# A change to a kernel

A Trainium2 kernel in raw Bass. Each change is traced through the code before it is run; then its result is given, and at the end why.

## The inputs

The reference program's inputs, by name, type and shape:

~~~text
x: float32 [8, 100, 512]
ctx_2048: float32 [8, 361, 512]
L0_attn_proj_in_w: float32 [512, 512]
L0_attn_proj_in_b: float32 [512]
L0_attn_proj_out_w: float32 [512, 512]
L0_attn_proj_out_b: float32 [512]
L0_attn_A: float32 [512, 16]
L0_attn_B_w: float32 [16, 512]
L0_attn_C_w: float32 [512, 16]
L0_attn_D_param: float32 [512]
L0_xattn_ln_w: float32 [512]
L0_xattn_ln_b: float32 [512]
L0_xattn_wq: float32 [2048, 512]
L0_xattn_wq_scale: float32 []
L0_xattn_q_in_scale: float32 [512]
L0_xattn_wqx: float32 [2048, 512]
L0_xattn_wqx_scale: float32 []
L0_xattn_qx_in_scale: float32 [512]
L0_xattn_wk: float32 [1024, 512]
L0_xattn_wk_scale: float32 []
L0_xattn_k_in_scale: float32 [512]
L0_xattn_wv: float32 [1024, 512]
L0_xattn_wv_scale: float32 []
L0_xattn_v_in_scale: float32 [512]
L0_xattn_w_kv_x: float32 [2048, 512]
L0_xattn_qln_w: float32 [128]
L0_xattn_qln_b: float32 [128]
L0_xattn_kln_w: float32 [128]
L0_xattn_kln_b: float32 [128]
L0_xattn_qxln_w: float32 [128]
L0_xattn_qxln_b: float32 [128]
L0_xattn_kxln_w: float32 [128]
L0_xattn_kxln_b: float32 [128]
L0_xattn_wproj: float32 [512, 4096]
L0_xattn_proj_w_scale: float32 []
L0_xattn_proj_in_scale: float32 []
L0_xattn_proj_smooth: float32 [4096]
L0_ffn_w1: float32 [2048, 512]
L0_ffn_b1: float32 [2048]
L0_ffn_w2: float32 [512, 2048]
L0_ffn_b2: float32 [512]
L1_attn_wq: float32 [512, 3072]
L1_attn_wkv_a: float32 [512, 192]
L1_attn_wkv_b: float32 [128, 4096]
L1_attn_wo: float32 [2048, 512]
L1_xattn_q_w: float32 [512, 512]
L1_xattn_q_b: float32 [512]
L1_xattn_k_w: float32 [512, 512]
L1_xattn_k_b: float32 [512]
L1_xattn_v_w: float32 [512, 512]
L1_xattn_v_b: float32 [512]
L1_xattn_k_img_w: float32 [512, 512]
L1_xattn_k_img_b: float32 [512]
L1_xattn_v_img_w: float32 [512, 512]
L1_xattn_v_img_b: float32 [512]
L1_xattn_o_w: float32 [512, 512]
L1_xattn_o_b: float32 [512]
L1_xattn_norm_q_w: float32 [512]
L1_xattn_norm_k_w: float32 [512]
L1_xattn_norm_k_img_w: float32 [512]
L1_ffn_w_gate_up: float32 [4096, 512]
L1_ffn_w_proj: float32 [512, 2048]
~~~

## The kernel

This version passes the check below. Parts that the changes do not touch are left out, as marked.

~~~python
import numpy as np
import concourse.bass as bass
from concourse import mybir
from contextlib import ExitStack
F32 = mybir.dt.float32
BF16 = mybir.dt.bfloat16
F32R = mybir.dt.float32r
I16 = mybir.dt.int16
ACT = mybir.ActivationFunctionType
ALU = mybir.AluOpType
AX_X = mybir.AxisListType.X
P = 128
B, T, D = 8, 100, 512
N = B * T
C = D // P
HALF = N // 2
TC = 361
S = 16
# ... lines 19 to 21 left out
PARAM_WIDTHS = dict(
# ... lines 23 to 25 left out
    b1=16, b2=4, q_b=4, k_b=4, v_b=4, k_img_b=4, v_img_b=4, o_b=4, nq_w=4, nk_w=4, nki_w=4,
)
PARAM_AT, _at = {}, 0
for _name, _w in PARAM_WIDTHS.items():
# ... lines 30 to 42 left out
def layer_norm(nc, core, tag, src, dst, eps, affine=None, fetch=None):
    QUARTER = N // 4
    with ExitStack() as ctx:
# ... lines 46 to 73 left out
        def _(act):
# ... lines 75 to 81 left out
            if affine:
                for i, tok in enumerate(quarters):
                    act.wait_ge(scaled, i + 1)
                    for c in range(C):
                        act.activation(dst[:, c, tok], cen[:, c, tok], ACT.Identity,
                                       scale=core.param(affine[0], c), bias=core.param(affine[1], c))
# ... lines 88 to 100 left out
        self.core, self.src, self.dst, self.eps = core, src, dst, eps
# ... lines 102 to 161 left out
def mixer_stage(nc, core, a, fetch):
    X = core.X
    with ExitStack() as ctx:
# ... lines 165 to 273 left out
        def _(act):
# ... lines 275 to 279 left out
            for n, (h, c) in enumerate(groups):
                act.wait_ge(sem["xp_mm"], n + 1)
                act.activation(xp[:, c, cols(h)], core.bank[n][:, 0:HALF], ACT.Identity,
                               bias=core.param("proj_in_b", c)).then_inc(sem["xp_ready"], 1)
# ... lines 284 to 292 left out
        def _(dve):
            def y_half(h):
                for c in range(C):
                    dve.wait_ge(sem["y_mm"], C * h + c + 1)
                    dve.scalar_tensor_tensor(y[:, c, cols(h)], xp[:, c, cols(h)], core.param("D_param", c),
                                             core.bank[OUT_BANK[h][c]][:, 0:HALF], ALU.mult, ALU.add).then_inc(sem["y_ready"], 1)
            def out_half(h):
                for c in range(C):
# ... lines 301 to 304 left out
                    dve.scalar_tensor_tensor(res[:, c, :], core.bank[OUT_BANK[h][c]][:, 0:HALF], core.param("proj_out_b", c),
                                             X[:, c, cols(h)], ALU.add, ALU.add).then_inc(sem["out_res"], 1)
            dve.memset(power[:, :, 0, :], 1.0).then_inc(sem["power_step"], 1)
            for e, ap in core.eps.items():
# ... lines 309 to 329 left out
            for h in range(2):
                dve.wait_ge(sem["delta_mm"], h + 1)
                dve.scalar_tensor_tensor(delta[:, cols(h)], core.bank[h][:, 0:HALF], 0.0, d_abs[:, cols(h)],
                                         ALU.max, ALU.add).then_inc(sem["delta_ready"], 1)
# ... lines 334 to 348 left out
        def _(pool):
            pool.memset(moved[:, :], 0.0).then_inc(sem["zeros"], 1)
            for n, (h, l) in enumerate(lag_groups):
# ... lines 352 to 358 left out
                pool.tensor_tensor(out, out, by_batch(prod[:, n % 4, :])[:, :, 0:m],
                                   ALU.add).then_inc(sem["acc_ready"], 1)
            for n, (h, c) in enumerate(groups):
                pool.wait_ge(sem["out_res"], n + 1)
                pool.tensor_tensor(X[:, c, cols(h)], X[:, c, cols(h)], res[:, c, :],
                                   ALU.add).then_inc(sem["out_ready"], 1)
# ... lines 365 to 377 left out
def norm_quantise_stage(nc, core, a, xq, w_raw, w3, w_vi, w_vt, early_in, values, last_rows):
    X, psum, ctxT = core.X, core.psum, core.ctx
# ... lines 380 to 384 left out
    with ExitStack() as ctx:
# ... lines 386 to 392 left out
        S_ = {n: core.sem(f"nq_{n}") for n in (
            "mean_ready", "cen_ready", "sq_ready", "var_ready", "all_ready", "one_ready", "inv_ready", "lno_ready",
            "one_inv", "ratio", "in_recip", "gains", "scaled", "clip_done", "exponent", "magic", "summed", "quantised",
            "w_scaled", "w_hi", "w_rest", "w_mid", "w_lo", "v_mm", "v_out")}
# ... lines 397 to 449 left out
        def _(act):
            def scale_weights(k):
# ... lines 452 to 454 left out
                for kind, width in zip(KINDS, KIND_COLS):
                    last = act.activation(w_raw[:, k, at:at + width], w_raw[:, k, at:at + width], ACT.Copy,
                                          scale=core.param(kind, k))
# ... lines 458 to 499 left out
        def _(dve):
# ... lines 501 to 512 left out
            def quantise(j):
# ... lines 514 to 524 left out
                dve.tensor_tensor(t, y[:, r], m[:, r], ALU.add).then_inc(S_["summed"], 1)
# ... lines 526 to 562 left out
def grouped_attention(nc, core, a, xq, w_raw, w3, kv_raw, o_raw, abs_sums):
    X, psum, ctxT = core.X, core.psum, core.ctx
    R2 = TILES[2][1]
    with ExitStack() as ctx:
# ... lines 567 to 585 left out
        S_ = {n: core.sem(f"qa_{n}") for n in (
# ... lines 587 to 591 left out
            "s_mm", "max_done", "nm_ready", "exp_done", "rsum_ready", "prob_ready", "pt_mm",
            "pt_out_act", "pt_out_dve", "o_mm", "o_read", "y_clip", "y_exp", "y_magic", "y_sum",
            "catq_ready", "proj_mm", "proj_out")}
# ... lines 595 to 625 left out
        def _(pe):
# ... lines 627 to 661 left out
            def scores(n):
# ... lines 663 to 669 left out
                mm.then_inc(S_["s_mm"], 1)
# ... lines 671 to 689 left out
            def project_out(g, quad, c, u):
# ... lines 691 to 694 left out
                if not early(u, 1):
                    pe.wait_ge(S_["proj_out"], u)
# ... lines 697 to 700 left out
                mm.then_inc(S_["proj_mm"], 1)
# ... lines 702 to 723 left out
        def _(act):
            def turned_out(n):
                act.wait_ge(S_["tx_mm"], n + 1)
                act.activation(kxT[:, :], psum[:, 5, 0:TC], ACT.Identity, scale=core.param("kxln_w"),
                               bias=core.param("kxln_b")).then_inc(S_["tx_out"], 1)
                act.wait_ge(S_["tt_mm"], n + 1)
                act.activation(qT[:, 0:2, :], psum[:, 7, 0:2 * T].rearrange("p (h t) -> p h t", t=T), ACT.Identity,
                               scale=core.param("qln_w"), bias=core.param("qln_b"))
                act.activation(kT[:, :], psum[:, 7, 2 * T:3 * T], ACT.Identity,
                               scale=core.param("kln_w"), bias=core.param("kln_b"))
                act.activation(qT[:, 2:4, :], psum[:, 7, 3 * T:5 * T].rearrange("p (h t) -> p h t", t=T), ACT.Identity,
                               scale=core.param("qxln_w"), bias=core.param("qxln_b")).then_inc(S_["tt_out"], 1)
# ... lines 736 to 748 left out
            def scale_w(g, slot, k):
# ... lines 750 to 752 left out
                for kind, width in zip(KINDS, KIND_COLS):
                    last = act.activation(w_raw[:, k, at:at + width], w_raw[:, k, at:at + width], ACT.Copy,
                                          scale=core.param(kind, k))
# ... lines 756 to 794 left out
        def _(dve):
# ... lines 796 to 802 left out
            def split_o(g, c):
                if c == 0:
                    dve.wait_ge(S_["o_in"], g * 16 + 16)
                if not early(g, 1):
                    dve.wait_ge(S_["proj_mm"], (g - 1) * B + 5 + c)
# ... lines 808 to 812 left out
            def token_stats(b, n):
# ... lines 814 to 817 left out
                dve.tensor_scalar(v[:, b % 2, :], psum[0:T, 2, 384:512], core.param("wv_scale")[0:T], None, ALU.mult)
# ... lines 819 to 844 left out
            def maxima(n):
                dve.wait_ge(S_["s_mm"], n + 1)
# ... lines 847 to 880 left out
            def add_out(quad, c, u):
                dve.wait_ge(S_["proj_mm"], u + 1)
                xs = X[:, c, quad * HALF:(quad + 1) * HALF]
                dve.scalar_tensor_tensor(xs, psum[:, 4, 0:HALF], out_scale[:, :], xs, ALU.mult, ALU.add).then_inc(
                    S_["proj_out"], 1)
# ... lines 886 to 909 left out
            for i, name in enumerate(names):
                dve.tensor_copy(wsc[:, i:i + 1], core.param(name)).then_inc(S_["scales"], 1)
            dve.wait_ge(S_["scales"], 5)
            dve.tensor_tensor(wsc2[:, :], wsc[:, :], wsc[:, :], ALU.mult).then_inc(S_["scales"], 1)
            dve.tensor_tensor(out_scale[:, :], core.param("proj_in_scale"), core.param("proj_w_scale"),
# ... lines 915 to 929 left out
        def _(pool):
# ... lines 931 to 939 left out
            def round_off(b, n):
                pool.wait_ge(S_["y_magic"], n + 1)
                pool.tensor_tensor(yt[:, :, :], yb[:, :, :], ym[:, :, :], ALU.add).then_inc(S_["y_sum"], 1)
                if not early(n, B):
                    pool.wait_ge(S_["proj_mm"], n - b % 4 - 4)
# ... lines 945 to 971 left out
def ternary_ffn_stage(nc, core, a, abs_sums, early):
    X, psum = core.X, core.psum
    LEAD = 3
    with ExitStack() as ctx:
# ... lines 976 to 987 left out
        S_ = {n: core.sem(f"tf_{n}") for n in (
            "totalled", "all_sum", "scale_ready", "half_ready", "part_hi", "part_lo", "last_mean",
            "low_ready", "w_ready", "h_mm", "hid_ready", "hi_ready", "h2_ready", "y_all", "y_out")}
# ... lines 991 to 1063 left out
        def _(act):
# ... lines 1065 to 1076 left out
            for at in range(2):
                for j in range(FC):
                    m, r = at * FC + j, j % 2
                    act.wait_ge(S_["h_mm"], m + 1)
                    act.activation(hid[:, r, :], psum[:, 4 + r, 0:HALF], ACT.Gelu,
                                   bias=core.param("b1", j)).then_inc(S_["hid_ready"], 1)
# ... lines 1083 to 1096 left out
        def _(dve):
# ... lines 1098 to 1121 left out
            def add_out(at, c, tok):
                dve.scalar_tensor_tensor(X[:, c, tok], psum[:, c, tok.start - at * HALF:tok.stop - at * HALF],
                                         core.param("b2", c), X[:, c, tok], ALU.add, ALU.add).then_inc(S_["y_out"], 1)
# ... lines 1125 to 1175 left out
def gated_ffn_stage(nc, core, a, w, scratch):
    X, psum = core.X, core.psum
    with ExitStack() as ctx:
# ... lines 1179 to 1188 left out
        S_ = {n: core.sem(f"gf_{n}") for n in (
            "zeroed", "part_hi", "part_lo", "h_mm", "gate_ready", "hid_ready", "hi_ready", "h2_ready", "y_all", "y_out",
            "sq_ready", "ssq_ready", "ssq_mm", "rms_ready", "inv_ready", "scaled_ready", "last_mean", "saved")}
# ... lines 1192 to 1311 left out
        def _(dve):
# ... lines 1313 to 1316 left out
            def scale_by_rms(half):
                for c in range(C):
# ... lines 1319 to 1321 left out
                    dve.tensor_tensor(X[:, c, half_of(half)], X[:, c, half_of(half)], scaled[:, c, :],
                                      ALU.add).then_inc(S_["y_out"], 1)
            def scale_last_by_rms(i):
# ... lines 1325 to 1332 left out
                dve.tensor_tensor(X[:, :, tok], X[:, :, tok], scaled[:, :, quarter(i)], ALU.add).then_inc(S_["y_out"], 1)
# ... lines 1334 to 1336 left out
                dve.tensor_tensor(nrm.cen[:, :, tok], X[:, :, tok],
                                  last_mean_at(i).unsqueeze(1).broadcast_to([P, C, QUARTER]),
                                  ALU.subtract).then_inc(nrm.cen_ready, 1)
            for u in range(2):
                for i in range(2):
                    nrm.center(dve, u, i)
            dve.memset(ssq[:, :, :], 0.0).then_inc(S_["zeroed"], 1)
            for i in range(2):
                nrm.scale(dve, 0, i)
            for c in range(C):
                low_part(0, c)
            for half in range(2):
                for j in range(FC):
                    m, r = half * FC + j, j % 2
                    dve.wait_ge(S_["gate_ready"], m + 1)
                    dve.wait_ge(S_["sq_ready"], m + 1)
                    dve.tensor_tensor(hid[:, r, :], gate[:, r, :], hidden_bank(m, 1), ALU.mult).then_inc(S_["hid_ready"], 1)
                    dve.wait_ge(S_["hi_ready"], m + 1)
                    dve.tensor_tensor(h2[:, r, 1, :], hid[:, r, :], h2[:, r, 0, :], ALU.subtract).then_inc(S_["h2_ready"], 1)
                    if not half and j in (0, 1):
                        nrm.scale(dve, 1, j)
                    if not half and j in (3, 4, 5, 6):
                        low_part(1, j - 3)
                    if half and j in (3, 4):
                        nrm.center(dve, 2, j - 3)
                    if half and j in (8, 9):
                        nrm.scale(dve, 2, j - 8)
                dve.wait_ge(S_["y_all"], half + 1)
                if half == 0:
                    dve.wait_ge(S_["rms_ready"], 2)
                    dve.reciprocal(rms[:, half, :], rms[:, half, :]).then_inc(S_["inv_ready"], 1)
                    dve.wait_ge(S_["inv_ready"], half + 1)
                    scale_by_rms(half)
            scale_last_by_rms(0)
            scale_last_by_rms(1)
            center_last(0)
            center_last(1)
            for i in range(2):
                nrm.scale(dve, 3, i)
        @block.gpsimd
        def _(pool):
            pool.wait_ge(S_["zeroed"], 1)
            pool.memset(sq[:, 0, 0:1], 0.0).then_inc(S_["sq_ready"], 2)
            pool.wait_ge(S_["sq_ready"], 2)
            for half in range(2):
                base = half * FC
                for j in range(FC):
                    m, r = base + j, j % 2
                    pool.wait_ge(S_["hid_ready"], m + 1)
                    pool.tensor_tensor(sq[:, r, :], hid[:, r, :], hid[:, r, :], ALU.mult).then_inc(S_["sq_ready"], 1)
                    pool.wait_ge(S_["sq_ready"], m + 3)
                    pool.tensor_tensor(ssq[:, half, :], ssq[:, half, :], sq[:, r, :],
                                       ALU.add).then_inc(S_["ssq_ready"], 1)
                    pool.wait_ge(S_["ssq_ready"], m + 1)
def fetch_gated_weights(sp, w, w_in, scratch):
    for i, arrived in enumerate(w_in):
        sp.dma_start(w[:, 4 * i:4 * i + 4].rearrange("p j u o -> p j (u o)").bitcast(F32),
                     scratch[i].rearrange("j p x -> p j x")).then_inc(arrived, 16)
NOPE, ROPE, LORA, HEADS = 128, 64, 128, 16
QUADS = HEADS // 4
LA_SCALE = float(1.0 / np.sqrt(NOPE + ROPE))
class LatentEarly:
    def __init__(self, nc, ctx):
        self.both = ctx.enter_context(nc.sbuf_tensor("la_w_both", [P, 2 * C * 2 * P], F32))
        self.w_a, self.w_rot = (self.both[:, i * C * 2 * P:(i + 1) * C * 2 * P].rearrange("p (c o) -> p c o", c=C)
                                for i in range(2))
        self.w_qt = ctx.enter_context(nc.sbuf_tensor("la_w_qt", [P, 4, D], F32))
        self.w_kt = ctx.enter_context(nc.sbuf_tensor("la_w_kt", [P, 4, LORA], F32))
        self.wa_in, self.wrot_in, self.keys_in = (nc.alloc_semaphore(f"la_{n}") for n in ("wa_in", "wrot_in", "keys_in"))
    def fetch(self, sp, a):
        sp.dma_start(self.w_a, a["la_a"]).then_inc(self.wa_in, 16)
        sp.dma_start(self.w_qt[:, :, :], a["la_qt"][0]).then_inc(self.keys_in, 16)
        sp.dma_start(self.w_kt[:, :, :], a["la_kt"][0]).then_inc(self.keys_in, 16)
        sp.dma_start(self.w_rot, a["la_rot"][0]).then_inc(self.wrot_in, 16)
class LastGated:
    def __init__(self, nc, ctx):
        self.gw, self.what, self.diff = (ctx.enter_context(nc.sbuf_tensor(f"gf_last_{x}", [P, 3, D], BF16))
                                         for x in ("w", "what", "diff"))
        self.made = ctx.enter_context(nc.sbuf_tensor("gf_last_made", [P, 3, D], F32R))
# ... lines 1416 to 1424 stand in the diff
    for half in range(2):
        for i in range(4):
            units += ([("rot", i, half)] if i < 2 else []) + [("q", i, half)]
    takes_out = {"q": "act", "rot": "dve"}
    RING = 6
    per_quad = {e: sum(takes_out[u[0]] == e for u in units) for e in ("act", "dve")}
    def taken(q):
        e = takes_out[units[q][0]]
        return e, sum(takes_out[u[0]] == e for u in units[:q + 1])
    with ExitStack() as ctx:
        def sb(name, shape, dt=F32):
            return ctx.enter_context(nc.sbuf_tensor(f"la_{name}", shape, dt))
        w_a, w_rot, w_qt, w_kt = early.w_a, early.w_rot, early.w_qt, early.w_kt
        w_q, w_vt = sb("w_q", [P, C, 4 * LORA]), sb("w_vt", [P, 4, LORA])
        w_o, w_vo = sb("w_o", [P, 4, D]), sb("w_vo", [P, 4, D])
        cos, sin, mask = sb("cos", [P, T]), sb("sin", [P, T]), sb("mask", [T, T])
        mask_b, ident_b = sb("mask_b", [T, 4, T], BF16), sb("ident_b", [T, T], BF16)
        lat, lat_s = sb("lat", [P, N]), sb("lat_s", [T, B, LORA])
        k_rot = sb("k_rot", [P, 2, N])
        qT, q_rot, oT = sb("qT", [P, 4, N]), sb("q_rot", [P, 2, N]), sb("oT", [P, 4, N])
        by_cos, by_sin = sb("by_cos", [P, 2, HALF]), sb("by_sin", [P, 2, HALF])
        mx, nm, sums, rsum = (sb(x, [T, 2, 4]) for x in ("mx", "nm", "sums", "rsum"))
        prob, pT = sb("prob", [T, 2, 4, T]), sb("pT", [T, 2, 4, T])
        spare = sb("spare", [P, 4])
        raw = sb("gf_raw", [P, 2, 3, D])
        mag, sign, scale = (sb(f"gf_{x}", [P, 2, 3, D], BF16) for x in ("mag", "sign", "scale"))
        gw = (sb("gf_w0", [P, 3, D], BF16), last.gw)
        what = (sb("gf_what0", [P, 3, D], BF16), last.what)
        made = (sb("gf_made0", [P, 3, D], F32R), last.made)
        big, diff = sb("gf_big", [P, 3, D], BF16), last.diff
        raw_in = [core.sem(f"la_gf_raw_in{r}") for r in range(2)]
        S_ = {n: core.sem(f"la_{n}") for n in (
            "tables_in", "values_in", "join_mm", "join_out", "lat_t", "lat_s_out", "lat_mm", "lat_out", "krot_parts", "krot_ready", "masks",
            "unit_mm", "act", "dve", "turned", "qrot_ready", "s_mm", "max_done", "nm_ready", "exp_done", "rsum_ready",
            "prob_ready", "pt_mm", "pt_out", "o_mm", "o_out", "proj_mm", "proj_out", "copied",
            "gw_ready", "mag_ready", "sign_ready", "sum_mm", "scale_ready", "big_ready", "big_scale", "what_ready",
            "diff_ready", "made_ready")}
        S_.update(wa_in=early.wa_in, wrot_in=early.wrot_in, keys_in=early.keys_in)
        core.held += [early.wa_in, early.wrot_in, early.keys_in]
        block = ctx.enter_context(nc.Block())
        def cols(h):
            return slice(h * HALF, (h + 1) * HALF)
        def four(table):
            return table[:, :].unsqueeze(1).broadcast_to([P, 4, T])
        def by_batch(ap):
            return ap.rearrange("p (b t) -> p b t", t=T)
        @block.sync
        def _(sp):
            def load_gated(g, x):
                sp.wait_ge(S_["gw_ready"], g * 4 + x + 1)
                sp.dma_start(raw[:, x % 2], a["gf_w"][g, x]).then_inc(
                    raw_in[x % 2], 16)
            def load_keys(at):
                sp.dma_start(w_qt[:, :, :], a["la_qt"][at]).then_inc(S_["keys_in"], 16)
                sp.dma_start(w_kt[:, :, :], a["la_kt"][at]).then_inc(S_["keys_in"], 16)
            def load_rot(at):
                sp.dma_start(w_rot[:, :, :], a["la_rot"][at]).then_inc(S_["wrot_in"], 16)
            sp.dma_start(cos[:, :], a["la_cos"]).then_inc(S_["tables_in"], 16)
            sp.dma_start(sin[:, :], a["la_sin"]).then_inc(S_["tables_in"], 16)
            sp.dma_start(mask[:, :], a["la_mask"]).then_inc(S_["tables_in"], 16)
            for g in range(QUADS):
                load_gated(g, 0)
                load_gated(g, 1)
                sp.wait_ge(S_["join_mm"], g * 8 + 4)
                if g + 1 < QUADS:
                    load_keys(g + 1)
                sp.dma_start(w_vt[:, :, :], a["la_vt"][g]).then_inc(S_["values_in"], 16)
                sp.dma_start(w_o[:, :, :], a["la_o"][g]).then_inc(S_["values_in"], 16)
                load_gated(g, 2)
                load_gated(g, 3)
                sp.wait_ge(S_["unit_mm"], g * len(units) + len(units) + 1)
                if g + 1 < QUADS:
                    load_rot(g + 1)
        @block.tensor
        def _(pe):
            ident = core.ident
            def scores(g, b):
                tok = slice(b * T, (b + 1) * T)
                pe.matmul(psum[0:T, b % 2, 0:4 * T], ident_b[:, :], mask_b[:, :, :], start=True, stop=False,
# ... lines 1504 to 1509 left out
                mm.then_inc(S_["s_mm"], 1)
# ... lines 1511 to 1516 left out
            def join_values(h, done):
                pe.wait_ge(S_["join_out"], done)
                pe.matmul(psum[:, 6, :], w_vt[:, h, :], w_o[:, h, :], start=True, stop=True).then_inc(S_["join_mm"], 1)
# ... lines 1520 to 1524 left out
            def weigh_values(g, b):
                n = g * B + b
                pe.wait_ge(S_["pt_out"], n + 1)
                pe.wait_ge(S_["o_out"], n + 1)
# ... lines 1529 to 1546 left out
            def quad(g, more):
                pe.wait_ge(S_["wrot_in"], 16 * g + 16)
                for q, (kind, i, h) in enumerate(units):
# ... lines 1550 to 1561 left out
                    if q in sum_after:
                        x, y = sum_after[q]
                        if (x, y) == (0, 0):
                            pe.wait_ge(S_["proj_out"], g * 2 * C + 2)
# ... lines 1566 to 1597 left out
                pe.wait_ge(S_["o_out"], g * B + B + 2)
                pe.wait_ge(S_["scale_ready"], g * 12 + 9 + 1)
                for i in range(2 * C):
                    c, h = i // 2, i % 2
                    pe.wait_ge(S_["proj_out"], g * 2 * C + i + 1)
                    for j in range(4):
                        mm = pe.matmul(psum[:, 6 + i % 2, 0:HALF], w_vo[:, j, c * P:(c + 1) * P], oT[:, j, cols(h)],
                                       start=(j == 0), stop=(j == 3))
                    mm.then_inc(S_["proj_mm"], 1)
# ... lines 1607 to 1611 left out
        def _(act):
# ... lines 1613 to 1634 left out
            act.activation(spare[:, 1:2], core.eps[1.0], ACT.Copy).then_inc(S_["proj_mm"], 1)
# ... lines 1636 to 1672 left out
        def _(dve):
            def maxima(g, b):
                n, r = g * B + b, b % 2
                dve.wait_ge(S_["s_mm"], n + 1)
# ... lines 1677 to 1705 left out
            def result_out(g, b):
                dve.wait_ge(S_["o_mm"], g * B + b + 1)
                dve.tensor_copy(oT[:, :, b * T:(b + 1) * T],
                                psum[:, 4 + b % 2, 0:4 * T].rearrange("p (h t) -> p h t", t=T)).then_inc(S_["o_out"], 1)
# ... lines 1710 to 1734 left out
            dve.memset(mx[:, 0, 0:1], 0.0).then_inc(S_["o_out"], 2)
            dve.memset(mx[:, 0, 1:2], 0.0).then_inc(S_["proj_out"], 2)
# ... lines 1737 to 1739 left out
            for g in range(QUADS):
                for q, (kind, i, h) in enumerate(units):
# ... lines 1742 to 1751 left out
                    if q in sum_after:
                        x, y = sum_after[q]
                        take_scale(g, x, y, 7)
                    if q in make_after:
                        ternary(g, make_after[q])
# ... lines 1757 to 1771 left out
                for i in range(2 * C):
                    c, h = i // 2, i % 2
                    dve.wait_ge(S_["proj_mm"], g * 2 * C + i + 2)
                    dve.tensor_tensor(Y[:, c, cols(h)], Y[:, c, cols(h)], psum[:, 6 + i % 2, 0:HALF],
                                      ALU.add).then_inc(S_["proj_out"], 1)
# ... lines 1777 to 1783 left out
        def _(pool):
            def through(g, x):
# ... lines 1786 to 1792 left out
                for y in range(3):
                    last = pool.tensor_tensor(made[r][:, y, :], gw[r][:, y, :], diff[:, y, :], ALU.add)
# ... lines 1795 to 1824 left out
        mm = pe.matmul(psum[0:T, 2 * (p % 2) + j, 0:TC], qn[rows, h // 4, b * T:(b + 1) * T],
                       kT[rows, h // 4, b, :], start=True, stop=True)
    return mm
def image_text_projections(nc, core, a, Y, qn, kT, v, rms, values, early, last, scratch, stored):
    X, psum = core.X, core.psum
# ... lines 1830 to 1833 left out
    with ExitStack() as ctx:
# ... lines 1835 to 1841 left out
        S_ = {n: core.sem(f"itp_{n}") for n in (
            "mean_ready", "cen_ready", "ln_sq_ready", "var_ready", "std_ready", "ln_inv_ready", "ln_normed",
            "w_q", "w_ki", "w_kt", "v_in", "kq_mm", "kq_out", "sq_ready", "sq_summed",
            "ssq_mm", "rms_ready", "inv_ready", "normed", "last_diff", "last_made")}
# ... lines 1846 to 1929 left out
        def _(act):
# ... lines 1931 to 1944 left out
            for n, g in enumerate(groups):
                for c in range(C):
                    if n and c == 2:
                        root(n - 1)
                    act.wait_ge(S_["kq_mm"], n * C + c + 1)
                    for x0, x1, _, bias, _ in segments(g):
                        last = act.activation(place(g)[:, c, x0:x1], psum[:, (n * C + c) % 4, x0:x1], ACT.Identity,
                                              bias=core.param(bias, c))
                    last.then_inc(S_["kq_out"], 1)
                act.wait_ge(S_["kq_out"], (n + 1) * C)
                if n:
                    act.wait_ge(S_["ssq_mm"], n)
                act.activation(sq[:, :, 0:width(g)], place(g), ACT.Square).then_inc(S_["sq_ready"], 1)
            root(len(groups) - 1)
        @block.gpsimd
        def _(pool):
            pool.memset(v[0:1, :, 2, :], 0.0)
            pool.tensor_tensor(last.diff[:, :, :], last.what[:, :, :], last.gw[:, :, :], ALU.subtract).then_inc(
                S_["last_diff"], 1)
            pool.wait_ge(S_["last_diff"], 1)
            pool.tensor_tensor(last.made[:, :, :], last.gw[:, :, :], last.diff[:, :, :], ALU.add).then_inc(
                S_["last_made"], 1)
            pool.wait_ge(S_["last_made"], 1)
            pool.dma_start(scratch[QUADS - 1, 3], last.made[:, :, :].rearrange("p u o -> p (u o)").bitcast(F32)).then_inc(
                stored, 16)
        @block.vector
        def _(dve):
            for q in range(4):
                dve.wait_ge(S_["mean_ready"], q // 2 + 1)
                mean = psum[:, 6 + q // 2, (q % 2) * QUARTER:(q % 2 + 1) * QUARTER]
                dve.tensor_tensor(Y[:, :, quarter_of(q)], Y[:, :, quarter_of(q)], spread(mean), ALU.subtract).then_inc(
                    S_["cen_ready"], 1)
            for h in range(2):
                dve.wait_ge(S_["std_ready"], h + 1)
                dve.reciprocal(std[:, half_of(h)], std[:, half_of(h)]).then_inc(S_["ln_inv_ready"], 1)
                dve.wait_ge(S_["ln_inv_ready"], h + 1)
                for q in (2 * h, 2 * h + 1):
                    dve.tensor_tensor(X[:, :, quarter_of(q)], Y[:, :, quarter_of(q)], spread(std[:, quarter_of(q)]),
                                      ALU.mult).then_inc(S_["ln_normed"], 1)
            for n, g in enumerate(groups):
                dve.wait_ge(S_["sq_ready"], n + 1)
                for i, terms in enumerate((2, 1)):
                    into, other = sq[:, 0:terms, 0:width(g)], sq[:, terms:2 * terms, 0:width(g)]
                    if n + i:
                        dve.wait_ge(S_["sq_summed"], 2 * n + i)
                    dve.tensor_tensor(into, into, other, ALU.add).then_inc(S_["sq_summed"], 1)
                if n + 1 == len(groups):
                    continue
                dve.wait_ge(S_["rms_ready"], n + 1)
                r = rms[:, n % 2, 0:width(g)]
                dve.reciprocal(r, r).then_inc(S_["inv_ready"], 1)
                dve.wait_ge(S_["inv_ready"], n + 1)
                for c in range(C):
                    for x0, x1, _, _, nw in segments(g):
                        last = dve.scalar_tensor_tensor(place(g)[:, c, x0:x1], place(g)[:, c, x0:x1], core.param(nw, c),
                                                        r[:, x0:x1], ALU.mult, ALU.mult)
                last.then_inc(S_["normed"], 1)
def image_text_attention(nc, core, a, qn, kT, v, last_rms, last_rows, oT, early):
    X, psum = core.X, core.psum
    PAIRS = HEADS // 2
    R2 = TILES[2][1]
    LAST = B * PAIRS - 1
    AT_ROOT = 400
    turns = {3: 0, 4: 1, 5: 2, 6: 3}
    with ExitStack() as ctx:
        def sb(name, shape, dt=F32):
            return ctx.enter_context(nc.sbuf_tensor(f"it_{name}", shape, dt))
        v_last = sb("v_last", [1, B, D])
        vb = sb("vb", [P, C])
        mx, nm = sb("mx", [T, 2, 4]), sb("nm", [T, 2, 4])
        sums, rs = sb("sums", [T, 2, 2, HEADS]), sb("rs", [T, 2, HEADS])
        rs_wide = sb("rs_wide", [T, 2, HEADS, HD])
        prob, pT = sb("prob", [T, 2, 2, TC]), sb("pT", [P, 2, 6, T])
        r_all = sb("r_all", [P, 2, C, T])
        w_o = early.w_qt
        o_raw = early.both[:, 0:2 * C * T].rearrange("p (i c t) -> p i c t", i=2, c=C)
        o_sum = early.both[:, 2 * C * T:3 * C * T].rearrange("p (c t) -> p c t", c=C)
        S_ = {n: core.sem(f"it_{n}") for n in (
            "wo_in", "last_in", "vb_ready", "s_mm", "max_done", "nm_ready", "exp_done", "pt_mm", "pt_out", "o_mm",
            "last_inv", "last_keys", "o_act", "rs_ready", "wide_ready", "r_out", "scaled", "summed", "o_out", "proj_mm", "proj_out")}
        block = ctx.enter_context(nc.Block())
        order = [(b, p) for b in range(B) for p in range(PAIRS)]
        @block.sync
        def _(sp):
            sp.dma_start(v_last[0:1, :, :], last_rows.unsqueeze(0)).then_inc(S_["last_in"], 16)
            sp.dma_start(w_o[:, :, :], a["it_o"]).then_inc(S_["wo_in"], 16)
        @block.tensor
        def _(pe):
            ident = core.ident
            def turn_roots(p, c):
                for seg in range(2):
                    mm = pe.transpose(psum[:, 2 * (p % 2) + seg, AT_ROOT:AT_ROOT + T],
                                      rs_wide[:, seg, 4 * c:4 * c + 4, :].rearrange("t h d -> t (h d)"), ident[0:T, 0:T])
                return mm
            def scores(b, p):
                if b == B - 1 and p == 0:
                    pe.wait_ge(S_["last_keys"], 1)
                mm = pair_scores(pe, psum, qn, kT, b, p)
                if b and p in turns:
                    pe.wait_ge(S_["wide_ready"], b)
                    mm = turn_roots(p, turns[p])
                mm.then_inc(S_["s_mm"], 1)
            def weigh(b, p):
                pe.wait_ge(S_["pt_out"], b * PAIRS + p + 1)
                if p == 0 and b == 0:
                    pe.wait_ge(S_["last_in"], 16)
                elif p == 0:
                    pe.wait_ge(S_["o_act"], b)
                c, slot = p // 2, p % 2
                def pieces(j):
                    h = 2 * p + j
                    rows, cols = slice((h % 4) * HD, (h % 4 + 1) * HD), slice(h * HD, (h + 1) * HD)
                    return psum[rows, 6, c * T:(c + 1) * T], psum[rows, 7, c * T:(c + 1) * T], cols
                for i in range(2):
                    for j in range(2):
                        img, _, cols = pieces(j)
                        pe.matmul(img, v[:, b, i, cols], pT[:, slot, 2 * i + j, :], start=(i == 0), stop=False)
                for j in range(2):
                    _, txt, cols = pieces(j)
                    pe.matmul(txt, v[0:R2, b, 2, cols], pT[0:R2, slot, 4 + j, :], start=True, stop=True)
                for j in range(2):
                    img, _, cols = pieces(j)
                    mm = pe.matmul(img, v_last[0:1, b, cols], pT[0:1, slot, 4 + j, :], start=False, stop=True)
                if p == PAIRS - 1:
                    mm.then_inc(S_["o_mm"], 1)
            def turn_probs(n, p):
                if n:
                    pe.wait_ge(S_["pt_out"], n)
                for j in range(2):
                    for i, (t0, rows) in enumerate(TILES):
                        mm = pe.transpose(psum[0:rows, 4 + i // 2, (2 * (i % 2) + j) * T:(2 * (i % 2) + j + 1) * T],
                                          prob[:, p % 2, j, t0:t0 + rows], ident[0:T, 0:T])
                mm.then_inc(S_["pt_mm"], 1)
            def keep_busy(count):
                for i in range(count):
                    pe.matmul(psum[:, 6 + i % 2, 0:HALF], core.ones[:, :], qn[:, i % C, 0:HALF], start=True, stop=True)
            keep_busy(8)
            for n, (b, p) in enumerate(order):
                pe.wait_ge(S_["exp_done"], n + 1)
                if n + 2 <= LAST:
                    scores(*order[n + 2])
# ... lines 2086 to 2107 stand in the diff
                act.wait_ge(S_["o_mm"], b + 1)
                if b:
                    act.wait_ge(S_["scaled"], b)
                for i in range(2):
                    last = act.activation(o_raw[:, i], psum[:, 6 + i, 0:4 * T].rearrange("p (c t) -> p c t", t=T), ACT.Copy)
                last.then_inc(S_["o_act"], 1)
            for n, (b, p) in enumerate(order):
                r = p % 2
                act.wait_ge(S_["nm_ready"], n + 1)
                if n >= 2:
                    act.wait_ge(S_["pt_mm"], n - 1)
                for j in range(2):
                    for seg, (x0, x1) in enumerate(((0, IMG), (IMG, TC))):
                        at, h = 2 * seg + j, 2 * p + j
                        last = act.activation(prob[:, r, j, x0:x1], psum[0:T, 2 * r + j, x0:x1], ACT.Exp, scale=IT_SCALE,
                                              bias=nm[:, r, at:at + 1], accum_out=sums[:, b % 2, seg, h:h + 1])
                last.then_inc(S_["exp_done"], 1)
                if p == 1 and b:
                    result_out(b - 1)
            result_out(B - 1)
        @block.vector
        def _(dve):
            def roots_out(p, c, b):
                if b:
                    dve.wait_ge(S_["summed"], b)
                dve.tensor_copy(r_all[:, :, c, :], psum[:, 2 * (p % 2):2 * (p % 2) + 2, AT_ROOT:AT_ROOT + T]).then_inc(
                    S_["r_out"], 1)
            def maxima(n):
                b, p = order[n]
                r = p % 2
                if n >= 2:
                    dve.wait_ge(S_["s_mm"], n - 1)
                dve.reduce_max(mx[:, r, 0:2], psum[0:T, 2 * r:2 * r + 2, 0:IMG], AX_X)
                dve.reduce_max(mx[:, r, 2:4], psum[0:T, 2 * r:2 * r + 2, IMG:TC], AX_X).then_inc(S_["max_done"], 1)
                if b and p in turns:
                    roots_out(p, turns[p], b - 1)
                dve.wait_ge(S_["max_done"], n + 1)
                dve.tensor_scalar(nm[:, r, :], mx[:, r, :], -IT_SCALE, None, ALU.mult).then_inc(S_["nm_ready"], 1)
            def roots(b):
                dve.wait_ge(S_["exp_done"], (b + 1) * PAIRS)
                if b:
                    dve.wait_ge(S_["wide_ready"], b)
                dve.reciprocal(rs[:, :, :], sums[:, b % 2]).then_inc(S_["rs_ready"], 1)
            def probs_out(n):
                dve.wait_ge(S_["pt_mm"], n + 1)
                dve.tensor_copy(pT[:, n % 2, 0:4, :], psum[:, 4, 0:4 * T].rearrange("p (i t) -> p i t", t=T))
                dve.tensor_copy(pT[0:R2, n % 2, 4:6, :],
                                psum[0:R2, 5, 0:2 * T].rearrange("p (i t) -> p i t", t=T)).then_inc(S_["pt_out"], 1)
            def normalise_last(i):
                if i < 2 * C:
                    c = i // 2
                    x0, x1, nw = ((0, IMG, "nki_w"), (IMG, TC, "nk_w"))[i % 2]
                    keys = kT[:, c, B - 1, x0:x1]
                    dve.wait_ge(S_["last_inv"], 1)
                    last = dve.scalar_tensor_tensor(keys, keys, core.param(nw, c), last_rms[:, x0:x1], ALU.mult, ALU.mult)
                    if i == 2 * C - 1:
                        last.then_inc(S_["last_keys"], 1)
            v_b, v_img_b = (core.params[:, PARAM_AT[x]:PARAM_AT[x] + C] for x in ("v_b", "v_img_b"))
            dve.tensor_tensor(vb[:, :], v_b, v_img_b, ALU.add).then_inc(S_["vb_ready"], 1)
            maxima(0)
            maxima(1)
            dve.reciprocal(last_rms, last_rms).then_inc(S_["last_inv"], 1)
            for n, (b, p) in enumerate(order):
                if n + 2 <= LAST:
                    maxima(n + 2)
                probs_out(n)
                normalise_last(n)
                if p == PAIRS - 1:
                    roots(b)
            for i, (p, c) in enumerate(turns.items()):
# ... lines 2178 to 2184 stand in the diff
                                         ALU.add).then_inc(S_["proj_out"], 1)
        @block.gpsimd
        def _(pool):
            pool.wait_ge(S_["vb_ready"], 1)
            for b in range(B):
                pool.wait_ge(S_["rs_ready"], b + 1)
                pool.tensor_copy(rs_wide[:, :, :, :], rs[:, :, :].unsqueeze(3).broadcast_to([T, 2, HEADS, HD])).then_inc(
                    S_["wide_ready"], 1)
                pool.wait_ge(S_["r_out"], (b + 1) * C)
                pool.wait_ge(S_["o_act"], b + 1)
                pool.tensor_tensor(r_all[:, :, :, :], o_raw[:, :, :, :], r_all[:, :, :, :], ALU.mult).then_inc(S_["scaled"], 1)
                pool.wait_ge(S_["scaled"], b + 1)
                pool.tensor_tensor(o_sum[:, :, :], r_all[:, 0], r_all[:, 1], ALU.add).then_inc(S_["summed"], 1)
                pool.wait_ge(S_["summed"], b + 1)
                pool.tensor_tensor(oT[:, :, b * T:(b + 1) * T], o_sum[:, :, :],
                                   vb[:, :].unsqueeze(2).broadcast_to([P, C, T]), ALU.add).then_inc(S_["o_out"], 1)
def build(nc, a):
    with ExitStack() as ctx:
        core = Core(nc)
        core.psum = ctx.enter_context(nc.psum_tensor("psum", [P, 8, 512], F32))
        core.bank = [core.psum[:, i, :] for i in range(8)]
        def sb(name, shape, dt=F32):
            return ctx.enter_context(nc.sbuf_tensor(name, shape, dt))
        core.X = sb("X", [P, C, N])
        core.params = sb("params", [P, NPARAM])
        core.ident, core.avg = sb("ident", [P, P]), sb("avg", [P, P])
        core.ones = sb("ones", [P, P])
        core.same64 = sb("same64", [P, P], BF16)
        consts = sb("consts", [P, 6])
        core.eps = {1e-5: consts[:, 0:1], 1e-6: consts[:, 1:2], 1.0: consts[:, 2:3],
                    float(np.finfo(np.float32).eps): consts[:, 3:4], -1.0: consts[:, 4:5], 1e-5 * 1e-5: consts[:, 5:6]}
        core.param = lambda name, c=0: core.params[:, PARAM_AT[name] + c:PARAM_AT[name] + c + 1]
        scratch = nc.dram_tensor("gf_ternary", (QUADS, 4, P, 3 * D), F32, kind="Internal").ap()
        values = nc.dram_tensor("it_values", (B, 3, P, D), F32, kind="Internal").ap()
        last_rows = nc.dram_tensor("it_last_rows", (B, D), F32, kind="Internal").ap()
        abs_sums = sb("tf_abs_sums", [P, G * B])
        with ExitStack() as front:
            core.ctx = front.enter_context(nc.sbuf_tensor("context", [P, C, B * TC], F32))
            w_raw = front.enter_context(nc.sbuf_tensor("qa_w_raw", [P, C, GW], F32))
            kv_raw = front.enter_context(nc.sbuf_tensor("qa_kv_raw", [P, 2, C, 256], F32))
            o_raw = front.enter_context(nc.sbuf_tensor("qa_o_raw", [P, 4, D], F32))
            w_vi = kv_raw[:, :, :, :].rearrange("p s c o -> p (s c o)").rearrange("p (c o) -> p c o", c=C)
            early_in = {n: nc.alloc_semaphore(f"early_{n}_in") for n in ("values", "context", "weights")}
            def fetch_early(sp):
                sp.dma_start(w_vi, a["it_vi"]).then_inc(early_in["values"], 16)
                sp.dma_start(o_raw[:, :, :], a["it_vt"]).then_inc(early_in["values"], 16)
                sp.dma_start(w_raw[:, :, :], a["qa_w"][0]).then_inc(early_in["weights"], 16)
                for b in range(B):
                    sp.dma_start(core.ctx[:, :, b * TC:(b + 1) * TC], a["context"][b]).then_inc(early_in["context"], 16)
            mixer_stage(nc, core, a, fetch_early)
            core.release()
            xq = front.enter_context(nc.sbuf_tensor("qa_xq", [P, 4, C, N], BF16))
            w3 = front.enter_context(nc.sbuf_tensor("qa_w3", [P, 2, 3, C, GW], BF16))
            norm_quantise_stage(nc, core, a, xq, w_raw, w3, w_vi, o_raw, early_in, values, last_rows)
            core.held += early_in.values()
            core.release()
            grouped_attention(nc, core, a, xq, w_raw, w3, kv_raw, o_raw, abs_sums)
            core.release()
        with ExitStack() as rest:
            stored = nc.alloc_semaphore("gf_stored")
            early = LatentEarly(nc, rest)
            ternary_ffn_stage(nc, core, a, abs_sums, early)
            core.release()
            Y = rest.enter_context(nc.sbuf_tensor("residual", [P, C, N], F32))
            last = LastGated(nc, rest)
            latent_attention_stage(nc, core, a, Y, early, last, scratch, stored)
            core.release()
            core.held.append(stored)
            image_text_stage(nc, core, a, Y, values, last_rows, early, last, scratch, stored)
        with nc.sbuf_tensor("gf_w", [P, FC, 3, D], F32R) as w:
            gated_ffn_stage(nc, core, a, w, scratch)
            core.release()
def k_major(w_t):
    k, o = w_t.shape
    return np.ascontiguousarray(w_t.reshape(k // P, P, o).transpose(1, 0, 2))
def columns(v):
    v = np.asarray(v)
    return np.broadcast_to(v.reshape(1, 1), (P, 1)) if v.size == 1 else v.reshape(-1, P).T
def group_major(parts):
    return np.ascontiguousarray(np.concatenate(
        [w.reshape(8, width, C, P).transpose(0, 3, 2, 1) for w, width in parts], axis=3))
EVEN_ODD = np.concatenate([np.arange(0, ROPE, 2), np.arange(1, ROPE, 2)])
# ... lines 2267 to 2287 left out
def lay_out(i):
    i = {k: np.asarray(v) for k, v in i.items()}
    l0, l1 = "L0_xattn_", "L1_xattn_"
    src = dict(proj_in_b="L0_attn_proj_in_b", proj_out_b="L0_attn_proj_out_b", D_param="L0_attn_D_param",
# ... lines 2292 to 2298 left out
               v_b=l1 + "v_b", k_img_b=l1 + "k_img_b", v_img_b=l1 + "v_img_b", o_b=l1 + "o_b",
# ... lines 2300 to 2330 left out
def kernel(**inputs):
# ... lines 2332 to 2335 left out
    aps = {n: nc.dram_tensor(f"in_{n}", v.shape, mybir.dt.from_np(v.dtype), kind="ExternalInput").ap()
           for n, v in arrays.items()}
    aps["out"] = nc.dram_tensor("out", (P, C, N), F32, kind="ExternalOutput").ap()
    build(nc, aps)
    r = _run(nc, [{f"in_{n}": v for n, v in arrays.items()}], core_ids=[0])
    out = r.results[0]["out"]
    return np.ascontiguousarray(out.transpose(2, 1, 0).reshape(B, T, D))
~~~

## The check

Each version is built for the chip and then run in the instruction-level simulator with its race detector on. The run must end, and the outputs must be finite and agree with the reference within bounds. A version can fail by a data race, a semaphore race, a deadlock, NaN or inf, wrong values, a read of memory that it has not written, or a refusal by the build. The simulator fills memory that was never written with NaN and refuses most reads of bytes that still belong to an earlier tile.

## Change 1, to the kernel above

~~~diff
--- before.py
+++ after.py
@@ -1416,9 +1416,9 @@
 def latent_attention_stage(nc, core, a, Y, early, last, scratch, stored):
     TIE = 0.5 + 2.0 ** -9
     prepare = {0: 0, 2: 1, 8: 2}
-    sum_after = {2: (0, 0), 3: (0, 1), 4: (0, 2), 5: (1, 0), 6: (1, 1), 7: (1, 2), 11: (2, 0)}
+    sum_after = {3: (0, 0), 4: (0, 1), 5: (0, 2), 6: (1, 0), 7: (1, 1), 8: (1, 2), 11: (2, 0)}
     sum_beside = {1: (2, 1), 4: (2, 2)}
-    make_after = {4: 0, 7: 1}
+    make_after = {5: 0, 8: 1}
     EXP_TABLE_AFTER = 9
     X, psum = core.X, core.psum
     units = []
@@ -2086,22 +2086,28 @@
                 turn_probs(n, p)
                 if n:
                     weigh(*order[n - 1])
-            weigh(B - 1, PAIRS - 1)
-            pe.wait_ge(S_["wide_ready"], B)
-            for p, c in turns.items():
-                if p >= 5:
-                    pe.wait_ge(S_["r_out"], (B - 1) * C + c - 1)
-                turn_roots(p, c).then_inc(S_["s_mm"], 1)
-            pe.wait_ge(S_["wo_in"], 16)
-            pe.wait_ge(S_["o_out"], B)
-            for i in range(2 * C):
-                c, h = i // 2, i % 2
+            def project(i):
+                c, h = i % C, i // C
                 if i >= 4:
                     pe.wait_ge(S_["proj_out"], i - 3)
                 for k in range(C):
                     mm = pe.matmul(psum[:, i % 4, 0:HALF], w_o[:, k, c * P:(c + 1) * P], oT[:, k, h * HALF:(h + 1) * HALF],
                                    start=(k == 0), stop=(k == C - 1))
                 mm.then_inc(S_["proj_mm"], 1)
+            weigh(B - 1, PAIRS - 1)
+            pe.wait_ge(S_["wo_in"], 16)
+            pe.wait_ge(S_["o_out"], B // 2)
+            project(0)
+            pe.wait_ge(S_["wide_ready"], B)
+            for p, c in turns.items():
+                if p >= 5:
+                    pe.wait_ge(S_["r_out"], (B - 1) * C + c - 1)
+                turn_roots(p, c).then_inc(S_["s_mm"], 1)
+            for i in range(1, C):
+                project(i)
+            pe.wait_ge(S_["o_out"], B)
+            for i in range(C, 2 * C):
+                project(i)
         @block.scalar
         def _(act):
             def result_out(b):
@@ -2178,7 +2184,7 @@
                 dve.wait_ge(S_["s_mm"], LAST + i)
                 roots_out(p, c, B - 1)
             for i in range(2 * C):
-                c, h = i // 2, i % 2
+                c, h = i % C, i // C
                 dve.wait_ge(S_["proj_mm"], i + 1)
                 xs = X[:, c, h * HALF:(h + 1) * HALF]
                 dve.scalar_tensor_tensor(xs, psum[:, i % 4, 0:HALF], core.param("o_b", c), xs, ALU.add,
~~~

### Trace

1. Hunks, in order.
 - Hunk 1 (`latent_attention_stage`): `sum_after` moves units 2..7 to 3..8 with the same (x, y) order. `make_after` goes from {4: 0, 7: 1} to {5: 0, 8: 1}. It touches the bank 7 sums, `scale_ready`, `proj_out`, and the weight buffers that `ternary` reads.
 - Hunk 2 (PE of `image_text_attention`): the projection becomes `project(i)` with `c, h = i % C, i // C`. `project(0)` goes before the last root transposes, 1..3 after them, and 4..7 after `o_out` reaches B. It touches PSUM banks 0..3, `w_o`, `oT`, `proj_mm`, `proj_out`, `s_mm`, `r_out`, `o_out`.
 - Hunk 3 (DVE): the same new index order for the residual add into `X`.

2. Hunk 1, order of the sums. `units` per half is rot0, q0, rot1, q1, q2, q3, so 12 units, 0..11. The old order of sums is (0,0), (0,1), (0,2), (1,0), (1,1), (1,2), (2,0), and the new order is identical, each of the first six one unit later. Key 8 is new and key 11 is kept, so none collides. PE and DVE both look up `sum_after[q]` from the same table, so increments and takes stay paired. The wait for (0,0), `pe.wait_ge(S_["proj_out"], g * 2 * C + 2)`, only moves later.

3. Hunk 1, the makes. Does each make still follow its three scales? Group 0's last sum is at 5 and its make at 5; group 1's are at 8 and 8. On DVE the printed code calls `take_scale` before `ternary` within a unit, so yes. At unit 8 `prepare` also starts x = 2, which would use slot 0 of the two-slot buffers; group 0 was issued for making at 5. The body of `ternary`, the code that uses `prepare` and most of the body of `through` are left out, so nothing more can be established there. The printed lines show no fault.

4. Hunks 2 and 3, index agreement. PE and DVE both use `c = i % C, h = i // C`: i=0 is (0,0), i=3 is (3,0), i=4 is (0,1), i=7 is (3,1). Banks are `i % 4` on both sides. For i=4 PE waits `proj_out` ≥ 1, the add that empties bank 0; for i=7 it waits ≥ 4, which empties bank 3. Reuse is closed by `pe.wait_ge(S_["proj_out"], i - 3)`.

5. Is `oT` complete for the early half? `project(0..3)` reads `oT[:, k, 0:400]`, batches 0..3. Pool increments `o_out` once per batch, and PE waits `o_out` ≥ B // 2 = 4. The half from 400 on is read only after `o_out` ≥ 8. `w_o` is covered by `wo_in` ≥ 16. Inputs are closed.

6. May `project(0)` write bank 0 where it stands? The last users are the scores of n = LAST - 1 = 62 (p = 6, banks 0 and 1). PE's final loop trip, n = 63, waited `exp_done` ≥ 64, and each exp waits `nm_ready`. On DVE `roots_out` for p = 6 precedes the `nm` write, and the Trainium skill (PSUM page) gives VectorE a strict FIFO queue. The earlier reads of bank 0 therefore end first. Pair 63 uses banks 2 and 3, also finished by `exp_done` 64. This step closes.

7. The root transposes after `project(0)`. `turns` is {3: 0, 4: 1, 5: 2, 6: 3}; banks are `2 * (p % 2) + seg`, columns 400:500.
 - p=3 writes banks 2, 3; p=4 writes banks 0, 1.
 - p=5 writes banks 2, 3 after `r_out` ≥ 7*4 + 1 = 29, so p=3 has been read.
 - p=6 writes banks 0, 1 after `r_out` ≥ 30, so p=4 has been read.
 Does the p=4 transpose spoil the result in bank 0, columns 0:400? A clear of written-bits leaves the data, by the Trainium skill's PSUM page, and the group of `project(0)` is already ended. The result stays. DVE reads it only after all four `roots_out`, when PE has finished p=6. Bank 0 is safe at that read.

8. Count of `s_mm`. `maxima(n)` waits n - 1 from n = 2, so the loop yields 62 increments for n = 2..63. The final roots bring 63, 64, 65, 66, and DVE waits `LAST + i` = 63..66. These match.

9. Now `project(1)` in bank 1. The lines run
 `turn_roots(p, c).then_inc(S_["s_mm"], 1)`
 `for i in range(1, C): project(i)`.
 For i=1 the branch `if i >= 4` is not taken, so PE issues four matmuls into `psum[:, 1, 0:400]` directly behind the p=6 transposes. Who may still be reading bank 1? At `s_mm` = 66 DVE is released for `roots_out(6, 3, 7)`, which copies `psum[:, 0:2, 400:500]`, that is banks 0 and 1 on all 128 partitions. Its completion is `r_out` = 32. PE's last known value is `r_out` ≥ 30. Nothing makes `project(1)` wait for 31 or 32.

10. Is disjointness of columns enough? The write is 0:400 and the read 400:500, so no byte is shared. But the Trainium skill's PSUM page says that a TensorE write and a VectorE read on one bank and quadrant at once raise `PSUM_COLLISION`, disjoint columns included, and that the guard must be by bank. The read and the matmuls cover the same four quadrants. The overlap is no remote schedule: the same transposes release DVE and stand just before `project(1)` on PE.

11. `project(2)` and `project(3)` in banks 2, 3. `roots_out(5, 2, 7)` reads banks 2:4 after `s_mm` = 65 and completes as `r_out` = 31. PE has not waited for 31 either, so these two writes are unordered with that read too. In the old text `pe.wait_ge(S_["o_out"], B)` stood before every projection. Pool produces the eighth `o_out` only after `r_out` ≥ 32, so that wait covered all the root reads. The new wait for 4 does not, and the wait for B now comes only before `project(4)`.

12. Deadlock? `project(0)` needs `o_out` 4, which Pool makes from batches 0..3 with roots turned in the main loop. `wide_ready` 8 needs `rs_ready` 8, from DVE after `exp_done` 64. DVE then needs `s_mm` 63..66, which PE gives, and `r_out` frees Pool to reach `o_out` 8. DVE's adds supply `proj_out`. No cycle.

13. Weighing. Data values, counts and progress hold on the printed lines. The fault is in steps 9 to 11: PE writes banks 1, 2 and 3 with no order against DVE's last root copies from those banks. Bytes are disjoint, so only a rule by bank catches it; the check names a PSUM bank conflict. Hunk 1's unseen bodies leave a smaller doubt. The forecast is a race between `project(1)` and `roots_out(6, 3, 7)` on bank 1.

Verdict before the run: it fails with a data race (chance of passing: 20 in 100).

### Result

The version failed with a data race.

~~~text
PsumBankConflict: PSUM bank conflict (core 0): DVE READ(psum) and the earlier PE WRITE(psum) both use PSUM bank 2, partitions 0-31, and nothing orders them: the earlier instruction is PE instruction #9092 and engine DVE is only synchronized with PE instructions through #9082.
Prior Instruction I-20379 :  PE Matmult out=[dt.float32@psum_set+1024:[[4096, 128], [1, 400]]] in=[dt.float32@residual_set+2400:[[3200, 128], [1, 400]], dt.float32@la_w_qt_set+1792:[[2048, 128], [1, 128]]] start_tensor_calc=False stop_tensor_calc=True tile_size=(128, 128) tile_position=(0, 0)  update:S[it_proj_mm]++1
Current Instruction I-21433 : DVE TensorCopy wait:S[it_summed]>=7 out=[dt.float32@it_r_all_set+200:[[800, 128], [400, 2], [1, 100]]] in=[dt.float32@psum_set+1424:[[4096, 128], [512, 2], [1, 100]]]  update:S[it_r_out]++1
~~~

## Trying a fix

Step 11 found it: the PE Matmult at `psum` 1024 is `project(2)`; the DVE TensorCopy at 1424 is `roots_out(5, 2, 7)`, both on bank 2. Steps 9 and 11 cover banks 1 and 3. One PE wait for `r_out` ≥ B * C before `project(1)` orders all three.

~~~diff
--- before.py
+++ after.py
@@ -2104,4 +2104,5 @@
                     pe.wait_ge(S_["r_out"], (B - 1) * C + c - 1)
                 turn_roots(p, c).then_inc(S_["s_mm"], 1)
+            pe.wait_ge(S_["r_out"], B * C)
             for i in range(1, C):
                 project(i)
~~~

DVE makes 28 root copies in its loop and 4 at the end, so `r_out` reaches exactly 32. All `s_mm` increments those copies need precede the wait, and Pool's `summed` ≥ 7 needs none of `project(1)` to `project(7)`, so no cycle arises. Banks 1, 2 and 3 are then free; `project(0)` stays early. The remaining risk is a fault hidden later, such as wrong values from hunk 1's left-out makes, and it looks small. Chance of passing: 91 in 100.

The patched version passed the check.

The run confirms that the wait closes the reported race and that no other fault follows in the simulator; the patched version was not run on a chip. The patch cures the fault. It gives up the overlap of `project(1)` to `project(3)` with the last root copies; only `project(0)` stays ahead of them. `project(1)` to `project(3)` still need not wait for the eighth `o_out`. Banks 2 and 3 need just `r_out` 31, so those two could go first if the adds and the waits for `proj_out` were fitted to that order; no run tried it. Hunk 1 was not tested alone.

## Why change 1 failed

The deciding rule goes by bank and quadrant, not by column; both the message and the Trainium skill's PSUM page state it. By that page a TensorE write meeting a VectorE read there raises `PSUM_COLLISION`, so on a chip the run would end with an error when the two overlap, and the read would most likely return some wrong data. Before the change, `pe.wait_ge(S_["o_out"], B)` ahead of every projection covered the root copies.

The trace in hindsight. The verdict before the run was right. Steps 9 to 11 decided it, and step 11 holds the very pair reported. Step 13 rightly names banks 1, 2 and 3, but its forecast picked "a race between `project(1)` and `roots_out(6, 3, 7)` on bank 1", while the run reported bank 2, where the earlier of the two DVE copies reads. The bank 1 pair is equally unordered in the failing code, but no run shows it; the patched version orders it too. Step 3 rested on left-out bodies. The patched version keeps the moved sums and makes and passes, which settles that doubt for this check in the simulator, though no run tried hunk 1 by itself.

To carry over. When PE work is moved ahead of a semaphore wait, list every PSUM bank whose reads and writes by other engines that wait also covered, and compare by bank and quadrant, not by column, before the new write.
